# A change to a kernel

A Trainium2 kernel in raw Bass. Each change is traced through the code before it is run; then its result is given, and at the end why.

## The inputs

From the reference program:

~~~python
kernel_name = 'mk_flamingo_gated_d4_seqx_r8_3ce2c0'
~~~

The reference program's inputs, by name, type and shape:

~~~text
x: float32 [16, 128, 256]
fside_S2_0: float32 [128]
ctx_2048: float32 [16, 128, 256]
mask_BxS2_ik0: int32 [16, 128]
mask_BxSxS2_ff0: float32 [16, 128, 128]
g_xattn: float32 [4]
g_ffn: float32 [4]
L0_xattn_k: float32 [16, 256]
L0_ffn_gate_w: float32 [256, 32]
L0_ffn_w_gate: float32 [32, 256, 96]
L0_ffn_w_up: float32 [32, 256, 96]
L0_ffn_w_down: float32 [32, 96, 256]
L1_xattn_Wq: float32 [256, 256]
L1_xattn_bq: float32 [256]
L1_xattn_Wk: float32 [256, 256]
L1_xattn_bk: float32 [256]
L1_xattn_Wv: float32 [256, 256]
L1_xattn_bv: float32 [256]
L1_xattn_Wo: float32 [256, 256]
L1_xattn_bo: float32 [256]
L1_xattn_ln_gamma: float32 [256]
L1_xattn_ln_beta: float32 [256]
L1_xattn_residual_scale: float32 []
L1_ffn_W_gate: float32 [16, 256]
L1_ffn_W_qkv: float32 [768, 256]
L2_xattn_wq: float32 [256, 2048]
L2_xattn_wk: float32 [256, 512]
L2_xattn_wv: float32 [256, 512]
L2_xattn_wo: float32 [2048, 256]
L2_xattn_wk_ctx: float32 [256, 512]
L2_xattn_wv_ctx: float32 [256, 512]
L2_xattn_q_norm_w: float32 [128]
L2_xattn_k_norm_w: float32 [128]
L2_ffn_gate_w: float32 [1024, 256]
L2_ffn_gate_b: float32 [1024]
L2_ffn_val_w: float32 [1024, 256]
L2_ffn_val_b: float32 [1024]
L2_ffn_out_w: float32 [256, 1024]
L2_ffn_out_b: float32 [256]
L3_xattn_wq: float32 [256, 256]
L3_xattn_bq: float32 [256]
L3_xattn_wk: float32 [256, 256]
L3_xattn_bk: float32 [256]
L3_xattn_wv: float32 [256, 256]
L3_xattn_bv: float32 [256]
L3_xattn_wo: float32 [256, 256]
L3_xattn_bo: float32 [256]
L3_ffn_w12: float32 [8, 256, 256]
L3_ffn_w3: float32 [8, 256, 128]
L3_ffn_router_w: float32 [8, 256]
L3_ffn_expert_bias: float32 [8]
L3_ffn_sw1: float32 [1024, 256]
L3_ffn_sw2: float32 [1024, 256]
L3_ffn_sw3: float32 [256, 1024]
~~~

## The kernel

This version passes the check below. Parts that the changes do not touch are left out, as marked.

~~~python
from contextlib import ExitStack
import concourse.bass as bass
import numpy as np
from concourse import mybir
ALU = mybir.AluOpType
ACT = mybir.ActivationFunctionType
AX = mybir.AxisListType
F32 = mybir.dt.float32
BF16 = mybir.dt.bfloat16
I32 = mybir.dt.int32
U16 = mybir.dt.uint16
B, P, C = 16, 128, 256
# ... lines 13 to 22 left out
class Chain:
    def __init__(self, eng, sem, per):
        self.eng, self.sem, self.per, self.base, self.n = eng, sem, per, None, per
    def turn(self, b):
        assert self.n == self.per, (self.sem, self.n, self.per)
# ... lines 28 to 45 left out
def hold(eng, sem, v, spare):
    eng.wait_ge(sem, v)
    eng.sem_inc(spare, 1)
# ... lines 49 to 523 left out
def phase_gating0(nc, D, G):
    NE, TOPK, SB = L0["NE"], L0["TOPK"], L0["SB"]
    CAP = 2 * (B * P * TOPK // NE)
    FLOOR = -3.0e38
    with Phase(nc, "gate0") as ph:
# ... lines 529 to 543 left out
        def turned(b):
            if b < SB:
                return xT[b % 4][:]
            return G["xnT"][:, :, (b - SB) * P:(b - SB + 1) * P]
# ... lines 548 to 557 left out
        def _(pe):
            def turn(b):
                pe.wait_ge(nm.xn_ready, b + 1)
                if b >= 2:
                    pe.wait_ge(xT_ready, b - 1)
                for k in range(KC):
                    last = pe.transpose(pT[b % 2][:, k * P:(k + 1) * P], nm.xn[b][:, k * P:(k + 1) * P], G["ident"][:])
                last.then_inc(xT_ps, 1)
            def scores(b):
                pe.wait_ge(xT_ready, b + 1)
                if b >= 2:
                    pe.wait_ge(steps, 2 * (b - 1))
                for k in range(KC):
                    last = pe.matmul(logit(b), lhsT=turned(b)[:, k, :], rhs=G["l0_gate_w"][:, k, :],
                                     start=(k == 0), stop=(k == KC - 1))
                last.then_inc(logits, 1)
            pe.wait_ge(*G["loaded"]["gate"])
            turn(0)
            for b in range(1, B):
                turn(b)
                scores(b - 1)
            scores(B - 1)
            pe.wait_ge(const_in, 48)
            pe.wait_ge(masks, 1)
            picked = chosen[:].rearrange("p b e -> p (b e)")
            pe.matmul(pR[:], lhsT=lower[:], rhs=picked, start=True, stop=True)
            for d in range(1, B):
                pe.matmul(pR[:, d * NE:], lhsT=onesb[:], rhs=picked[:, 0:(B - d) * NE], start=False, stop=True,
                          skip_group_check=True)
            for b in range(SB):
                last = pe.matmul(pC[:, 0:NE], lhsT=onesb[:], rhs=chosen[:, b, :], start=(b == 0), stop=(b == SB - 1))
            last.then_inc(ranks, 1)
        @block.scalar
        def _(act):
            for b in range(B):
                act.wait_ge(xT_ps, b + 1)
                if 4 <= b < SB:
                    act.wait_ge(logits, b - 3)
                act.activation(turned(b), pT[b % 2][:, 0:C].rearrange("p (k t) -> p k t", k=KC),
                               ACT.Copy).then_inc(xT_ready, 1)
            act.wait_ge(steps, 2 * B + 2)
            act.activation(probs[:], probs[:], ACT.Exp).then_inc(exp_done, 1)
        @block.vector
        def _(dve):
            ch = Chain(dve, steps, 2 * B + 13)
            ch.turn(0)
            def best(b):
                dve.wait_ge(logits, b + 1)
                ch(dve.max(top[:, b, :], logit(b)))
                ch(dve.match_replace(replaced[:, b, :], top[:, b, :], logit(b), FLOOR))
            nm.statistics(dve, 0)
            nm.statistics(dve, 1)
            for b in range(B):
                if b % nm.GROUP == 1 and b // nm.GROUP + 2 < B // nm.GROUP:
                    nm.statistics(dve, b // nm.GROUP + 2)
                if b >= SB + len(nm.ring):
                    dve.wait_ge(xT_ps, b - len(nm.ring) + 1)
                nm.normalise(dve, b)
                if b >= 3:
                    best(b - 3)
            for b in range(B - 3, B):
                best(b)
            dve.tensor_scalar(chosen[:], replaced[:], FLOOR, None, ALU.is_equal).then_inc(masks, 1)
            for t in range(2):
                L = pL[t][:, 0:B // 2 * NE].rearrange("p (b e) -> p b e", e=NE)
                ch(dve.tensor_tensor(probs[:, t::2, :], L, top[:, t::2, 0:1].to_broadcast([P, B // 2, NE]),
                                     ALU.subtract))
            dve.wait_ge(masks, 1)
            dve.wait_ge(ranks, 1)
            ch(dve.tensor_scalar(need[:], pC[:, 0:NE], 1.0 / P, 63.5 / P, ALU.mult, ALU.add))
            ch(dve.tensor_scalar(need[:], need[:], ROUND, -ROUND, ALU.add, ALU.add))
            ch(dve.tensor_tensor(prod[:], need[:].unsqueeze(1).to_broadcast([P, NE, NE]),
                                 below[:].rearrange("p (e f) -> p e f", e=NE), ALU.mult))
            ch(dve.tensor_reduce(offs[:], prod[:], AX.X, ALU.add))
            R = pR[:].rearrange("p (b e) -> p b e", e=NE)
            ch(dve.scalar_tensor_tensor(slot[:], R[:, 0:SB, :], 1.0, offs[:].unsqueeze(1).to_broadcast([P, SB, NE]),
                                        ALU.add, ALU.add))
            ch(dve.tensor_tensor(slot[:], slot[:], chosen[:, 0:SB, :], ALU.mult))
            ch(dve.scalar_tensor_tensor(until[:], need[:], float(P), offs[:], ALU.mult, ALU.add))
            dve.wait_ge(exp_done, 1)
            ch(dve.tensor_tensor(probs[:], probs[:], chosen[:], ALU.mult))
            ch(dve.tensor_reduce(red[:], probs[:], AX.X, ALU.add))
# ... lines 640 to 646 stand in the diff
    CH, NC, KT, EC = 384, 8, 3, 4
    XR, YR, GR = 6, 3, 2
    early, late = range(SB, SB + L0["EARLY"]), range(SB + L0["EARLY"], B)
    items = ([("dense", b, c) for b in early for c in range(NC)] + [("routed", j, 0) for j in range(NT)]
             + [("dense", b, c) for b in late for c in range(NC)])
    Q, R0 = len(items), len(early) * NC
    R1 = R0 + NT
    turns = []
    for q in range(Q + 1):
        if R0 <= q + 2 < R1:
            turns.append(("routed", q + 2 - R0))
        if 0 < q:
            turns.append(("hidden", q - 1))
    at = {t: i for i, t in enumerate(turns)}
    outs = {}
    for kind, i, c in items:
        outs.setdefault((kind, i), len(outs))
# ... lines 664 to 671 stand in the diff
        pG, pU, pT, pO = ([ph.ps(f"{n}{i}") for i in range(2)] for n in ("pG", "pU", "pT", "pO"))
        act_g, hid, hidw = ([ph.sb(f"{n}{i}", [P, CH]) for i in range(2)] for n in ("act_g", "hid", "hidw"))
        hT = [ph.sb(f"hT{i}", [P, KT, P]) for i in range(2)]
        xg = [ph.sb(f"xg{i}", [P, C]) for i in range(XR)]
        xgT = [ph.sb(f"xgT{i}", [P, KC, P]) for i in range(2)]
        y = [ph.sb(f"y{i}", [P, C]) for i in range(YR)]
        yk_all = ph.sb("yk", [P, GR, TOPK * C])
        yk = [yk_all[:, i, :].rearrange("p (k c) -> p k c", k=TOPK) for i in range(GR)]
        slots, slot_i = ph.sb("slots", [P, SB, TOPK]), ph.sb("slot_i", [P, SB, TOPK], I32)
        weight, match = ph.sb("weight", [P, SB, TOPK]), ph.sb("match", [P, TOPK, NE])
        starts = ph.sb("starts", [1, NT])
        passed = yk_all[0:1, :, :].rearrange("p g c -> p (g c)")[:, 0:NT * NE].rearrange("p (j e) -> p j e", e=NE)
        owner, owner_i = ph.sb("owner", [1, NT]), ph.sb("owner_i", [1, NT], I32)
        dx, dy, slot, w_all, xnT = G["route_x"], G["route_y"], G["slot"], G["w_all"], G["xnT"]
        (const_in, steps, slotted, owners, turned, turn_read, gu_ps, silu_done, gated, ready, down_done, out_read,
         scattered, combined) = (
            ph.sem(n) for n in ("const_in", "steps", "slotted", "owners", "turned", "turn_read", "gu_ps", "silu_done",
                                "gated", "ready", "down_done", "out_read", "scattered", "combined"))
        xg_in, y_out = [ph.sem(f"xg_in{i}") for i in range(XR)], [ph.sem(f"y_out{i}") for i in range(YR)]
        yk_in = [ph.sem(f"yk_in{i}") for i in range(GR)]
        lanes = LaneSums(ph, D, G)
        block = ph.block()
        @block.sync
        def _(sp):
            def load(j):
                sp.dma_start(xg[j % XR][:], dx[j * P:(j + 1) * P, :]).then_inc(xg_in[j % XR], 16)
            sp.dma_start(starts[:], D["c_starts0"].unsqueeze(0)).then_inc(const_in, 16)
            lanes_early = len(early) * NC // 3
            lanes.load(sp, 0)
            lanes.load(sp, 1)
            for n in range(2, lanes_early + 1):
                lanes.load(sp, n)
            sp.wait_ge(scattered, 16 * TOPK * SB)
            for j in range(XR):
                load(j)
            for j in range(4):
                sp.wait_ge(turned, at["routed", j] + 1)
                load(j + XR)
            for j in range(NT):
                if j + 4 + XR < NT:
                    sp.wait_ge(turned, at["routed", j + 4] + 1)
                    load(j + 4 + XR)
                sp.wait_ge(out_read, outs["routed", j] + 1)
                sp.dma_start(dy[j * P:(j + 1) * P, :], y[j % YR][:]).then_inc(y_out[j % YR], 16)
            for n in range(lanes_early + 1, lanes_early + 3):
                lanes.load(sp, n)
            sp.wait_ge(down_done, R1)
            sp.wait_ge(combined, 1)
            G["load"](sp, "small")
            for n in range(lanes_early + 3, B):
                lanes.load(sp, n)
        @block.gpsimd
        def _(pool):
            pool.wait_ge(*G["zeroed"])
# ... lines 726 to 732 stand in the diff
                pool.wait_ge(y_out[r], 16 * len(range(r, NT, YR)))
            for b in range(SB):
# ... lines 735 to 740 stand in the diff
        @block.tensor
        def _(pe):
            pe.wait_ge(*G["loaded"]["moe"])
            expert = {}
            def place(t):
                if t >= 2:
                    pe.wait_ge(turn_read, t - 1)
                return pT[t % 2]
            def turn_routed(j):
                bank = place(at["routed", j])
                pe.wait_ge(xg_in[j % XR], 16 * (j // XR + 1))
                for k in range(KC):
                    last = pe.transpose(bank[:, k * P:(k + 1) * P], xg[j % XR][:, k * P:(k + 1) * P], G["ident"][:])
                last.then_inc(turned, 1)
            def turn_hidden(q):
                bank = place(at["hidden", q])
                pe.wait_ge(ready, q + 1)
                if items[q][0] == "routed":
                    last = pe.transpose(bank[0:HID, 0:P], hidw[q % 2][:, 0:HID], G["ident"][:])
                else:
                    for k in range(KT):
                        last = pe.transpose(bank[:, k * P:(k + 1) * P], hidw[q % 2][:, k * P:(k + 1) * P],
                                            G["ident"][:])
                last.then_inc(turned, 1)
            def up(q):
                kind, i, c = items[q]
                if q >= 2:
                    pe.wait_ge(ready, q - 1)
                if kind == "dense":
                    for j, ps in enumerate((pG, pU)):
                        for k in range(KC):
                            w = W["e_gu"][:, k, :].rearrange("p (e t i) -> p e t i", t=2, i=HID)
                            last = pe.matmul(ps[q % 2][:, 0:CH].rearrange("p (e i) -> p e i", i=HID),
                                             lhsT=xnT[:, k, (i - SB) * P:(i - SB + 1) * P],
                                             rhs=w[:, c * EC:(c + 1) * EC, j, :], start=(k == 0), stop=(k == KC - 1))
                else:
                    if i == 0:
                        pe.wait_ge(owners, 1)
                        expert[0] = pe.value_load(owner_i[0:1, 0:1], min_val=0, max_val=NE - 1)
                    pe.wait_ge(turn_read, at["routed", i] + 1)
                    for k in range(KC):
                        last = pe.matmul(pG[q % 2][:, 0:2 * HID], lhsT=xgT[i % 2][:, k, :],
                                         rhs=W["e_gu"][:, k, bass.ds(expert[i] * 2 * HID, 2 * HID)], start=(k == 0),
                                         stop=(k == KC - 1))
                last.then_inc(gu_ps, 1)
                if kind == "routed" and i + 1 < NT:
                    expert[i + 1] = pe.value_load(owner_i[0:1, i + 1:i + 2], min_val=0, max_val=NE - 1)
            def down(q):
                kind, i, c = items[q]
                o = outs[kind, i]
                pe.wait_ge(turn_read, at["hidden", q] + 1)
                if c == 0 and o >= 2:
                    pe.wait_ge(out_read, o - 1)
                if kind == "dense":
                    for k in range(KT):
                        last = pe.matmul(pO[o % 2][:, 0:C], lhsT=hT[q % 2][:, k, :], rhs=W["e_down"][:, c * KT + k, :],
                                         start=(c == 0 and k == 0), stop=(c == NC - 1 and k == KT - 1))
                else:
                    w = W["e_downx"].rearrange("p k c -> p (k c)")[:, bass.ds(expert[i] * C, C)]
                    last = pe.matmul(pO[o % 2][:, 0:C], lhsT=hT[q % 2][0:HID, 0, :], rhs=w, start=True, stop=True)
                last.then_inc(down_done, 1)
            for q in range(Q + 2):
                if q < Q:
                    up(q)
                if R0 <= q + 2 < R1:
                    turn_routed(q + 2 - R0)
                if 0 < q <= Q:
                    turn_hidden(q - 1)
                if q >= 2:
                    down(q - 2)
        @block.scalar
        def _(act):
            def evict_routed(j):
                t = at["routed", j]
                act.wait_ge(turned, t + 1)
                if j >= 2:
                    act.wait_ge(gu_ps, R0 + j - 1)
                act.activation(xgT[j % 2][:].rearrange("p k t -> p (k t)"), pT[t % 2][:, 0:C],
                               ACT.Copy).then_inc(turn_read, 1)
            def evict_hidden(q):
                t = at["hidden", q]
                act.wait_ge(turned, t + 1)
                if q >= 2:
                    act.wait_ge(down_done, q - 1)
                if items[q][0] == "routed":
                    act.activation(hT[q % 2][0:HID, 0, :], pT[t % 2][0:HID, 0:P], ACT.Copy).then_inc(turn_read, 1)
                else:
                    act.activation(hT[q % 2][:].rearrange("p k t -> p (k t)"), pT[t % 2][:, 0:CH],
                                   ACT.Copy).then_inc(turn_read, 1)
            def silu(q):
                n = HID if items[q][0] == "routed" else CH
                act.wait_ge(gu_ps, q + 1)
                if q >= 2:
                    act.wait_ge(ready, q - 1)
                act.activation(act_g[q % 2][:, 0:n], pG[q % 2][:, 0:n], ACT.Silu).then_inc(silu_done, 1)
            for q in range(Q + 1):
                if q < Q:
                    silu(q)
                if R0 <= q + 2 < R1:
                    evict_routed(q + 2 - R0)
                if q > 0:
                    evict_hidden(q - 1)
        @block.vector
        def _(dve):
            ch = Chain(dve, steps, 256)
            ch.turn(0)
            def weigh(b):
                at_slot = slot[:, b, :].unsqueeze(1).to_broadcast([P, TOPK, NE])
                ch(dve.tensor_tensor(match[:], at_slot, bc(slots[:, b, :], NE), ALU.is_equal))
                ch(dve.tensor_tensor(match[:], match[:], w_all[:, b, :].unsqueeze(1).to_broadcast([P, TOPK, NE]),
                                     ALU.mult))
                ch(dve.tensor_reduce(weight[:, b, :], match[:], AX.X, ALU.add))
            def own():
                dve.wait_ge(const_in, 16)
                ch(dve.tensor_tensor(passed, bc(starts[:], NE),
                                     G["until"][0:1, :].unsqueeze(1).to_broadcast([1, NT, NE]), ALU.is_ge))
                ch(dve.tensor_reduce(owner[:], passed, AX.X, ALU.add))
                dve.tensor_scalar(owner_i[:], owner[:], float(NE - 1), None, ALU.min).then_inc(owners, 1)
            def multiply(q):
                kind, i, c = items[q]
                dve.wait_ge(silu_done, q + 1)
                if q >= 2:
                    dve.wait_ge(turned, at["hidden", q - 2] + 1)
                if kind == "routed":
                    dve.tensor_tensor(hidw[q % 2][:, 0:HID], act_g[q % 2][:, 0:HID], pG[q % 2][:, HID:2 * HID],
                                      ALU.mult).then_inc(ready, 1)
                else:
                    n = dense_q.index(q)
                    dve.tensor_tensor(hid[q % 2][:], act_g[q % 2][:], pU[q % 2][:, 0:CH], ALU.mult).then_inc(gated, 1)
                    dve.wait_ge(gated, n + 1)
                    dve.tensor_tensor(hidw[q % 2][:].rearrange("p (e i) -> p e i", i=HID),
                                      hid[q % 2][:].rearrange("p (e i) -> p e i", i=HID),
                                      bc(w_all[:, i, c * EC:(c + 1) * EC], HID), ALU.mult).then_inc(ready, 1)
            def finish(q):
                kind, i, c = items[q]
                if q != lastq[kind, i]:
                    return
                bank = pO[outs[kind, i] % 2][:, 0:C]
                dve.wait_ge(down_done, q + 1)
                if kind == "routed":
                    if i >= YR:
                        dve.wait_ge(y_out[i % YR], 16 * (i // YR))
                    dve.tensor_copy(y[i % YR][:], bank).then_inc(out_read, 1)
# ... lines 884 to 895 stand in the diff
            ch(ins)
            dve.tensor_scalar(slot_i[:], slots[:], -1.0, None, ALU.add).then_inc(slotted, 1)
            for q in range(Q + 5):
                if q < Q:
                    multiply(q)
                if q in weight_at:
                    weigh(weight_at[q])
                if q == R0 - 2:
                    ch(dve.tensor_scalar(weight[:], weight[:], G["tg"][:, 4:5], None, ALU.mult))
                if q == 1:
                    own()
                if 2 <= q <= Q + 1:
                    finish(q - 2)
# ... lines 909 to 915 stand in the diff
        self.G, self.ps_q, self.ps_k, self.kt, self.spread = G, ps_q, ps_k, k_tiles, spread
        self.rows_ready, self.turned_ps, self.ready = (ph.sem(n) for n in ("rows_ready", "turned_ps", "qk_ready"))
        self.blank, self.whole_read = ph.sem("blank"), ph.sem("whole_read")
        self.q = ph.sb("q_rows", [P, NH, SLOT])
        self.k = ph.sb("k_rows", [P, 4 * k_tiles, SLOT])
        if spread == "k":
            self.plain = [ph.sb(f"qT{i}", [P, 4, P]) for i in range(2)]
            self.blocks = [ph.sb(f"kT{i}", [P, k_tiles, 4, P]) for i in range(2)]
        else:
            self.plain = [ph.sb(f"kT{i}", [P, k_tiles, P]) for i in range(2)]
            self.blocks = [ph.sb(f"qT{i}", [P, 4, 4, P]) for i in range(2)]
    def clear_rows(self, pool):
        pool.memset(self.q[:], 0.0)
        pool.memset(self.k[:], 0.0).then_inc(self.rows_ready, 1)
    def clear_blocks(self, pool):
        for t in self.blocks:
            pool.memset(t[:], 0.0).then_inc(self.blank, 1)
    def tensor(self, pe, b):
        pe.wait_ge(self.rows_ready, b + 2)
        after(pe, self.ready, b)
        for m in range(4):
            pe.transpose(self.ps_q[:, m * P:(m + 1) * P], self.q[:, 4 * m:4 * m + 4, :].rearrange("p h d -> p (h d)"),
                         self.G["ident"][:])
        for m in range(self.kt):
            last = pe.transpose(self.ps_k[:, m * P:(m + 1) * P],
                                self.k[:, 4 * m:4 * m + 4, :].rearrange("p h d -> p (h d)"), self.G["ident"][:])
        last.then_inc(self.turned_ps, 1)
    def scalar(self, act, b, p):
        act.wait_ge(self.turned_ps, b + 1)
        if isinstance(b, int) and b == 0:
            act.wait_ge(self.blank, 2)
        k, q = self.ps_k[:, 0:self.kt * P], self.ps_q[:, 0:4 * P]
        whole, parts = (q, k) if self.spread == "k" else (k, q)
        act.activation(self.plain[p][:].rearrange("p m t -> p (m t)"), whole, ACT.Copy).then_inc(self.whole_read, 1)
        self.strip(act, p, parts, 0)
        self.strip(act, p, parts, 1)
    def strip(self, act, p, parts, s):
        r = slice(SLOT * s, SLOT * (s + 1))
        return act.activation(self.blocks[p][r, :, s, :], parts[r, :].rearrange("p (m t) -> p m t", t=P), ACT.Copy)
    def scalar_rest(self, act, b, p):
        parts = self.ps_k[:, 0:self.kt * P] if self.spread == "k" else self.ps_q[:, 0:4 * P]
        self.strip(act, p, parts, 2)
        self.strip(act, p, parts, 3).then_inc(self.ready, 1)
def project(pe, out, xT, w, cols=slice(None)):
    for k in range(KC):
        last = pe.matmul(out, lhsT=xT[:, k, :], rhs=w[:, k, cols], start=(k == 0), stop=(k == KC - 1))
    return last
def phase_l1_attention(nc, D, G):
    W = G["W"]
    with Phase(nc, "l1x") as ph:
        pT, pQK, pV, pTq, pTk = (ph.ps(n) for n in ("pT", "pQK", "pV", "pTq", "pTk"))
        pS = [ph.ps("pS0"), ph.ps("pS1")]
        pO = ph.ps("pO")
        nm = Norm(ph, G, pT)
        tq = Turned(ph, G, pTq, pTk, spread="q")
        cT = [ph.sb(f"cT{i}", [P, KC, P]) for i in range(2)]
        v = [ph.sb(f"v{i}", [P, NH, SLOT]) for i in range(2)]
        oT = ph.sb("oT", [P, 4 * P])
        sc = [ph.sb(f"sc{i}", [P, 4 * P]) for i in range(2)]
        ex = [ph.sb(f"ex{i}", [P, 4, P]) for i in range(2)]
        den, rec = ph.sb("den", [P, NH]), ph.sb("rec", [P, NH])
        att = ph.sb("att", [P, C])
        attT = ph.sb("attT", [P, KC, P])
        delta = ph.sb("delta", [P, C])
        zed = [ph.sb(f"zed{i}", [P, C]) for i in range(2)]
        stats, mv, rstd = ph.sb("stats", [P, 6]), ph.sb("mv", [P, 2]), ph.sb("rstd", [P, 1])
        bq, bo, gam, bet = (ph.sb(n, [P, C]) for n in ("bq", "bo", "gam", "bet"))
        rs = ph.sb("rs", [P, 1])
        mask_i = ph.sb("mask_i", [P, B], I32)
        upper = ph.sb("upper", [P, B])
        (mask_in, consts, cT_ready, qkv_ps, v_ready, sc_ps, clipped, exp_done, pv_done, oT_ready, back_ps, den_steps,
         att_ready, attT_ps, attT_ready, out_ps, delta_ready, stats1, stats2, rstd2, zed_ready, tail_pool) = (
            ph.sem(n) for n in ("mask_in", "consts", "cT_ready", "qkv_ps", "v_ready", "sc_ps", "clipped", "exp_done",
                                "pv_done", "oT_ready", "back_ps", "den_steps", "att_ready", "attT_ps", "attT_ready", "out_ps", "delta_ready",
                                "stats1", "stats2", "rstd2", "zed_ready", "tail_pool"))
        v_clear = ph.sem("v_clear")
        first_half = (("S0", 2), ("out", 4), ("stats", 0), ("qk", 1), ("V3", 3), ("oT", 3),
                      ("S1", 2), ("v", 1), ("V0", 2), ("rows", 1), ("S2", 2), ("normalise", 0), ("zed", 4),
                      ("turn", 1), ("back", 3), ("divide", 3), ("V1", 2), ("spread", 1), ("xT", 0))
        order = first_half + (("S3", 2), ("attT", 3), ("V2", 2))
# ... lines 996 to 1661 left out
def phase_l2(nc, D, G):
# ... lines 1663 to 1665 left out
    HID = 1024
    HT = HID // P
    with Phase(nc, "l2x") as ph:
# ... lines 1669 to 1697 left out
        def take(n):
            nonlocal room
            room += n
            assert room <= spent.shape[1]
            return spent[:, room - n:room]
        f_gate_b, f_val_b, f_out_b, f_gate, f_val = (take(n) for n in (HID, HID, C, HID, HID))
        f_hqT = take(HID // 2).bitcast(BF16).rearrange("p (k t) -> p k t", k=HT)
        f_qx_y = take(C)
        f_th = ph.sb("f_th", [P, HID])
        f_qx_q, f_qh_q = ph.sb("f_qx_q", [P, C], BF16), ph.sb("f_qh_q", [P, HID], BF16)
# ... lines 1708 to 1747 left out
        def half(j):
# ... lines 1749 to 1758 left out
        def _(pe):
# ... lines 1760 to 1839 left out
            def f_up(c, n):
# ... lines 1841 to 1847 left out
                project(pe, pF[:], f_xqT, w, half(n // 2)).then_inc(F["gv_ps"], 1)
# ... lines 1849 to 1942 left out
        def _(act):
# ... lines 1944 to 1983 left out
            def f_tanh(c, j):
                act.wait_ge(F["gv_read"], 4 * c + 2 * j + 1)
                after(act, F["qh_steps"], 4 * c)
                act.activation(f_th[:, half(j)], f_gate[:, half(j)], ACT.Tanh, scale=0.5).then_inc(F["tanh_done"], 1)
# ... lines 1988 to 2054 left out
        def _(pool):
# ... lines 2056 to 2066 left out
            def f_product(c, j):
                pool.wait_ge(F["gv_read"], 4 * c + 2 * j + 2)
                pool.tensor_tensor(f_val[:, half(j)], f_val[:, half(j)], f_gate[:, half(j)],
# ... lines 2070 to 2123 left out
        def _(dve):
# ... lines 2125 to 2215 left out
            def f_evict(c, p, n):
# ... lines 2217 to 2223 left out
                dve.scalar_tensor_tensor(dst[:, half(j)], pF[:], f_step[p][:, n % 2:n % 2 + 1], rows[:, half(j)],
                                         ALU.mult, ALU.add).then_inc(F["gv_read"], 1)
            def f_hidden(c, j):
                dve.wait_ge(F["tanh_done"], 2 * c + j + 1)
                dve.wait_ge(F["prod_done"], 2 * c + j + 1)
                dve.scalar_tensor_tensor(f_th[:, half(j)], f_th[:, half(j)], 1.0, f_val[:, half(j)], ALU.add,
# ... lines 2230 to 2315 left out
def phase_l3_ffn(nc, D, G, out):
    NE, TOPK, CH, NC = 8, 2, 256, 4
    NT = (B * P * TOPK + NE * (P - 1)) // P
    EARLY, PACE0 = 10, 10
    FLOOR, XR, YR, GR = -3.0e38, 8, 3, 4
    items = ([("shared", b, c) for b in range(EARLY) for c in range(NC)] + [("routed", j, 0) for j in range(NT)]
             + [("shared", b, c) for b in range(EARLY, B) for c in range(NC)])
    Q, R0 = len(items), EARLY * NC
    R1 = R0 + NT
# ... lines 2325 to 2327 left out
    for q in range(Q + 1):
        if R0 <= q + 2 < R1:
# ... lines 2330 to 2338 left out
    with Phase(nc, "l3f") as ph:
# ... lines 2340 to 2347 left out
        sel, selb = ph.sb("sel", [P, TOPK, B * NE]), ph.sb("selb", [P, B * NE], BF16)
        red, slot = ph.sb("red", [P, B]), ph.sb("slot", [P, B * NE])
        need, offs, until = (ph.sb(n, [P, NE]) for n in ("need", "offs", "until"))
        prod = ph.sb("prod", [P, TOPK, B * NE])
        slots, slot_i = ph.sb("slots", [P, TOPK, B]), ph.sb("slot_i", [P, TOPK, B], I32)
        weight, total = ph.sb("weight", [P, TOPK, B]), ph.sb("total", [P, B])
# ... lines 2354 to 2359 left out
        yk = [ph.sb(f"yk{i}", [P, TOPK, C]) for i in range(GR)]
        dx, dy = G["route_x"], G["route_y"]
        W = G["W"]
        (const_in, logits, exp_done, steps, chosen, ranked, owners, slotted, turned, turn_read, gu_ps,
         silu_done, hid_done, down_done, out_read, scattered, combined, stored) = (
            ph.sem(n) for n in ("const_in", "logits", "exp_done", "steps", "chosen", "ranked", "owners",
                                "slotted", "turned", "turn_read", "gu_ps", "silu_done", "hid_done", "down_done",
                                "out_read", "scattered", "combined", "stored"))
        xg_in, y_out = [ph.sem(f"xg_in{i}") for i in range(XR)], [ph.sem(f"y_out{i}") for i in range(YR)]
        yk_in = [ph.sem(f"yk_in{i}") for i in range(GR)]
# ... lines 2370 to 2376 left out
        def _(sp):
# ... lines 2378 to 2385 left out
            sp.wait_ge(scattered, 16 * TOPK * B)
# ... lines 2387 to 2394 left out
            for b in range(B):
                sp.wait_ge(combined, b + 1)
# ... lines 2397 to 2399 left out
        def _(pool):
# ... lines 2401 to 2403 left out
            for b in range(B):
                for k in range(TOPK):
                    pool.wait_ge(gu_ps, PACE0 + 2 * (TOPK * b + k) // 3)
# ... lines 2407 to 2410 left out
            for b in range(B):
                if b >= GR:
                    pool.wait_ge(combined, b - GR + 1)
                pool.wait_ge(gu_ps, min(R1 + 1 + 3 * b // 2, Q))
                for k in range(TOPK):
                    pool.indirect_dma_start(yk[b % GR][:, k, :], None, dy,
                                            bass.IndirectOffsetOnAxis(slot_i[:, k, b:b + 1], 0)
                                            ).then_inc(yk_in[b % GR], 16)
        @block.tensor
        def _(pe):
# ... lines 2421 to 2445 left out
            def up(q):
# ... lines 2447 to 2462 left out
                last.then_inc(gu_ps, 1)
# ... lines 2464 to 2497 left out
            for q in range(Q + 2):
                if q < Q:
                    up(q)
                if R0 <= q + 2 < R1:
                    turn_routed(q + 2 - R0)
                if 0 < q <= Q:
# ... lines 2504 to 2514 left out
        def _(act):
# ... lines 2516 to 2520 left out
            def evict_routed(j):
                t = at["routed", j]
                act.wait_ge(turned, t + 1)
                if j >= 2:
                    act.wait_ge(gu_ps, R0 + j - 1)
# ... lines 2526 to 2534 left out
            def silu(q):
                _, n = sources(q)
                act.wait_ge(gu_ps, q + 1)
# ... lines 2538 to 2542 left out
            for q in range(Q + 1):
                if q < Q:
                    silu(q)
                if R0 <= q + 2 < R1:
# ... lines 2547 to 2556 left out
        def _(dve):
# ... lines 2558 to 2580 left out
            def route_slots():
# ... lines 2582 to 2591 left out
                ch(dve.tensor_tensor(prod[:], sel[:], slot[:].unsqueeze(1).to_broadcast([P, TOPK, n]), ALU.mult))
# ... lines 2593 to 2601 left out
            def route_weights():
                n = B * NE
                ch(dve.tensor_tensor(prod[:], sel[:], score[:].rearrange("p b e -> p (b e)").unsqueeze(1)
                                     .to_broadcast([P, TOPK, n]), ALU.mult))
# ... lines 2606 to 2609 left out
                ch(dve.scalar_tensor_tensor(weight[:], weight[:], G["tg"][:, 7:8],
                                            total[:].unsqueeze(1).to_broadcast([P, TOPK, B]), ALU.mult, ALU.mult))
# ... lines 2612 to 2631 left out
            def combine_at(b):
                return R1 + 4 + 3 * b // 2
            def combine(b):
                x = G["x_all"][:, b, :]
                assert lastq["shared", b] + 2 <= combine_at(b)
                dve.wait_ge(out_read, outs["shared", b] + 1)
                dve.wait_ge(yk_in[b % GR], 16 * TOPK * (b // GR + 1))
                ch(dve.scalar_tensor_tensor(x, yk[b % GR][:, 0, :], weight[:, 0, b:b + 1], x, ALU.mult, ALU.add))
                ch(dve.scalar_tensor_tensor(x, yk[b % GR][:, 1, :], weight[:, 1, b:b + 1], x, ALU.mult, ALU.add))
                dve.sem_inc(combined, 1)
# ... lines 2642 to 2649 left out
            for q in range(Q + 3):
                if q < Q:
# ... lines 2652 to 2666 left out
                if 2 <= q <= Q + 1:
                    finish(q - 2)
                for b in range(B):
                    if combine_at(b) == q:
                        combine(b)
def program(nc, D, out):
    with ExitStack() as top:
# ... lines 2674 to 2693 left out
        W["e_downx"] = small[0:L0["HID"], 64:64 + 32 * C].rearrange("p (k n) -> p k n", k=32)
        rows = P * L0["NT"]
# ... lines 2696 to 2716 left out
        def load(sp, what):
# ... lines 2718 to 2723 left out
            if what == "zero":
                sp.dma_start(G["route_x"].rearrange("(j p) c -> p j c", p=P),
                             D["c_zero"].unsqueeze(1).to_broadcast([P, L0["NT"], C])).then_inc(sems["zero"], 16)
# ... lines 2727 to 2736 left out
        with Phase(nc, "moe_data") as md:
            SB, NE = L0["SB"], L0["NE"]
            G["xn_kept"] = [md.sb(f"xn{b}", [P, C]) for b in range(SB)]
            G["xnT"], G["w_all"] = md.sb("xnT", [P, KC, (B - SB) * P]), md.sb("w_all", [P, B, NE])
            G["slot"] = md.sb("slot", [P, SB, NE])
# ... lines 2742 to 2766 left out
def constants():
# ... lines 2768 to 2770 left out
    half = np.outer(t.astype(np.float32), freq).astype(np.float32)
    angle = np.concatenate([half, half], axis=1)
    return {
# ... lines 2774 to 2790 left out
        "c_starts0": (P * np.arange(L0["NT"])).astype(np.float32),
# ... lines 2792 to 2848 left out
~~~

## The check

Each version is built for the chip and then run in the instruction-level simulator with its race detector on. The run must end, and the outputs must be finite and agree with the reference within bounds. A version can fail by a data race, a semaphore race, a deadlock, NaN or inf, wrong values, a read of memory that it has not written, or a refusal by the build. The simulator fills memory that was never written with NaN and refuses most reads of bytes that still belong to an earlier tile.

## Change 1, to the kernel above

~~~diff
--- before.py
+++ after.py
@@ -640,7 +640,7 @@
             ch(dve.reciprocal(rec[:], red[:]))
             ch(dve.tensor_tensor(probs[:], probs[:], bc(rec[:], NE), ALU.mult))
             dve.scalar_tensor_tensor(G["w_all"][:], R, float(CAP), probs[:], ALU.is_lt, ALU.mult)
-L0 = {"NE": 32, "TOPK": 8, "SB": 9, "EARLY": 4, "HID": 96}
+L0 = {"NE": 32, "TOPK": 8, "SB": 9, "EARLY": 3, "HID": 96}
 L0["NT"] = (L0["SB"] * P * L0["TOPK"] + L0["NE"] * (P - 1)) // P
 def phase_l0_ffn(nc, D, G):
     NE, TOPK, SB, NT, HID = L0["NE"], L0["TOPK"], L0["SB"], L0["NT"], L0["HID"]
@@ -664,8 +664,8 @@
     lastq = {(kind, i): q for q, (kind, i, c) in enumerate(items)}
     dense_q = [q for q, item in enumerate(items) if item[0] == "dense"]
     lane_at = {dense_q[3 * n + 2]: n for n in range(B)}
-    combine_at = {R1 + 4 + 5 * b // 2: b for b in range(SB)}
-    assert len(combine_at) == SB and max(combine_at) <= Q + 4
+    combine_at = {R1 + 5 + 3 * b + half: (b, half) for b in range(SB) for half in range(2)}
+    assert len(combine_at) == 2 * SB and max(combine_at) <= Q + 4
     weight_at = {2 + 2 * b: b for b in range(SB)}
     W = G["W"]
     with Phase(nc, "moe") as ph:
@@ -726,7 +726,7 @@
             pool.wait_ge(slotted, 1)
             for b in range(SB):
                 for k in range(TOPK):
-                    pool.wait_ge(gu_ps, 1 + 5 * (TOPK * b + k) // 12)
+                    pool.wait_ge(gu_ps, 1 + 11 * (TOPK * b + k) // 36)
                     pool.indirect_dma_start(dx, bass.IndirectOffsetOnAxis(slot_i[:, b, k:k + 1], 0), G["xn_kept"][b][:],
                                             None).then_inc(scattered, 16)
             for r in range(YR):
@@ -735,6 +735,7 @@
                 if b >= GR:
                     pool.wait_ge(combined, b - GR + 1)
                 for k in range(TOPK):
+                    pool.wait_ge(gu_ps, R1 + 3 * (TOPK * b + k) // 8)
                     pool.indirect_dma_start(yk[b % GR][:, k, :], None, dy,
                                             bass.IndirectOffsetOnAxis(slot_i[:, b, k:k + 1], 0)
                                             ).then_inc(yk_in[b % GR], 16)
@@ -884,12 +885,14 @@
                 else:
                     x = G["x_all"][:, i, :]
                     dve.scalar_tensor_tensor(x, bank, G["tg"][:, 4:5], x, ALU.mult, ALU.add).then_inc(out_read, 1)
-            def combine(b):
+            def combine(b, half):
                 x = G["x_all"][:, b, :]
-                dve.wait_ge(yk_in[b % GR], 16 * TOPK * (b // GR + 1))
-                for k in range(TOPK):
+                if half == 0:
+                    dve.wait_ge(yk_in[b % GR], 16 * TOPK * (b // GR + 1))
+                for k in range(half * TOPK // 2, (half + 1) * TOPK // 2):
                     ch(dve.scalar_tensor_tensor(x, yk[b % GR][:, k, :], weight[:, b, k:k + 1], x, ALU.mult, ALU.add))
-                dve.sem_inc(combined, 1)
+                if half == 1:
+                    dve.sem_inc(combined, 1)
             lanes.start(dve)
             for b in range(SB):
                 ins = dve.max(slots[:, b, :], slot[:, b, :])
@@ -909,7 +912,7 @@
                 if q in lane_at:
                     lanes.vector(dve, lane_at[q], lane_at[q] % 2)
                 if q in combine_at:
-                    combine(combine_at[q])
+                    combine(*combine_at[q])
             lanes.finish(dve)
 class Turned:
     def __init__(self, ph, G, ps_q, ps_k, k_tiles=4, spread="k"):
~~~

### Trace

**1. The hunks.**
- `"EARLY": 4` becomes 3. This moves `early`, `late`, `R0`, `R1`, `outs`, `lane_at` and `lanes_early`.
- `combine_at` gets two entries per block, `(b, half)`, and its assert counts 2·SB.
- Scatter pacing on `gu_ps` becomes `1 + 11 * (TOPK * b + k) // 36`.
- Each yk gather gains `wait_ge(gu_ps, R1 + 3 * (TOPK * b + k) // 8)` on the gpsimd queue.
- `combine(b, half)` does four of the eight adds; it waits on `yk_in` in half 0 and increments `combined` in half 1.
- The call unpacks the tuple.

**2. Constants.** NT = (9·128·8 + 32·127)//128 = 13280//128 = 103. `early` is blocks 9 to 11 and `late` 12 to 15. Q = 24 + 103 + 32 = 159, R0 = 24, R1 = 127 (formerly 32 and 135). The `combine_at` keys are 132 + 3b + half: 132, 133, 135, 136, ..., 156, 157. All 18 are distinct, and 157 ≤ Q + 4 = 163, so the assert holds. The DVE loop runs to 163 and reaches every key. `dense_q` keeps 56 entries and index 47 is the largest used. No tile changes size.

**3. Parities and accumulators.** The routed outs now begin at o = 3 instead of 4, so a routed tile uses the other pO bank. Does any line assume the old parity? `down` and `finish` both index `outs[kind, i] % 2`, and `if c == 0 and o >= 2: pe.wait_ge(out_read, o - 1)` follows o. `finish` increments `out_read` in item order, which is the o order. For o = 3 (q = 24) PE waits for 2, meaning o = 1 has been evicted from the same bank. `y[i % YR]` and `y_out` count by i, independent of o. The pG, hT and hidw slots go by q, and `xgT[j % 2]` waits `gu_ps` ≥ R0 + j − 1, the matmuls of j − 2. All of these follow the variables.

**4. Weights and owners.** `weight_at` puts the last weigh, b = 8, at q = 18. The scaling by `tg` is at q == R0 − 2 = 22, still after it. `own()` at q = 1 precedes `up(24)`, which waits `owners`. `passed` occupies 103·32 = 3296 of the 4096 elements in `yk_all`; it is used at q = 1, and the gathers overwrite it only after every y tile is stored, which descends from `owners`. The order is intact.

**5. Scatter pacing.** b = 0, k = 0 waits for 1; index 35 waits for 1 + 385//36 = 11; index 71 waits for 1 + 781//36 = 22. Could PE block before count 22? Its first need of routed data is `turn_routed(0)` in loop q = 22, issued after `up(22)`, when `gu_ps` reaches 23. So the pool releases the last scatter without PE passing that point. The old last value, 30, stood similarly under 31.

**6. Lane loads ahead of the scatter wait.** `lanes_early` = 24//3 = 8, so SP issues lanes 2 to 8 before `sp.wait_ge(scattered, ...)`. The body of `lanes.load` is left out. The printed calls, two loads up front and a `lane_at[q] % 2` slot, show two buffers, so load 8 reuses the slot of lane 6. Lane 6 runs at `dense_q[20]` = q 20. PE held at `turn_routed(0)` in loop 22 has issued `up(22)`, so DVE can perform `multiply(20)` and lane 6; `finish(18)` returns at once because 18 is not a last chunk. SP then reaches the xg loads. Lane 7, at q = 23, would lie beyond PE's block, but its slot is wanted only by load 9, issued after the y stores. The margin is two items, and nothing printed reaches past it.

**7. Late lane loads.** Load 9 needs slot 1 from lane 7 (q = 23); load 10 needs lane 8 at `dense_q[26]` = 129. Lane 9 runs at q = 132, lane 10 at 135, lane 11 at 138. SP reaches load 9 after the last y store, which needs the routed finish at DVE q = 128. Then SP waits for `combined` ≥ 1, now at q = 133, before loading "small" and lane 11, consumed at 138. Lanes 9 and 10, used around that point, are already issued ahead of the wait. There is no cycle. The "small" load overwrites `e_downx`; `sp.wait_ge(down_done, R1)` covers all routed down matmuls, since their count follows q.

**8. Gather pacing.** For b, k = 7 the wait is R1 + 3(8b + 7)//8 = R1 + 3b + 2: 129 at b = 0, 141 at b = 4, 153 at b = 8, all ≤ 159. DVE reaches `combine(b, 0)` at q = R1 + 5 + 3b after `multiply(q)`, which implies `gu_ps` ≥ R1 + 6 + 3b. Hence the pool's wait is met before DVE can be stuck there. For b ≥ 2 the pool also waits `combined` ≥ b − 1, given by half 1 of block b − 2 at q = R1 + 3b, before R1 + 5 + 3b. At b = 2 that is 133 against 138; at b = 8, 151 against 156. No cycle appears.

**9. Split combine.** Half 0 covers k = 0..3, half 1 covers 4..7; precedence gives `half * 8 // 2` = 0 or 4 and `(half+1)*8//2` = 4 or 8. Half 1 has no `yk_in` wait. Does anything order its reads of `yk`? Half 0 ran earlier on the same DVE queue and waited for 128·(b//2 + 1), all eight gathers; the sequencer does not pass that wait. The next writer of the slot, block b + 2, cannot start until `combined`, incremented only in half 1. Thus `yk_in` also carries only one block's increments at a time, which matters because the Trainium skill states that partial counts from overlapping DMAs can satisfy a wait early.

**10. The running x.** Between the halves DVE performs `multiply` and `finish`. `finish` writes `x_all` for dense i ≥ 9 only; combine writes b ≤ 8. Each add passes through `ch`. The Trainium skill says same-engine read-after-write needs a semaphore; the body of `Chain.__call__` is left out, but the same `ch` links consecutive adds to x and its total call count is unchanged at 103. `combined` follows the last `ch` as before. The order of additions into x is k = 0..7, so rounding is unchanged.

**11. Weighing.** No cycle, unordered access or changed sum was found. The riskiest new access is half 1's read of `yk`, closed by half 0's wait together with `if half == 1: dve.sem_inc(combined, 1)`. The residual risk is the unseen lane-sum class, whose load 8 now has a tighter margin. The forecast is that the version passes.

Verdict before the run: it passes the check (chance of passing: 87 in 100).

### Result

The version passed the check. It also gave the right result on a Trainium2 chip.

## Why change 1 passed

A near version deadlocked:

~~~text
DeadlockException: Deadlock detected!
simulate(): machine quiescent with 10 timeline(s) still parked — deadlock:
  Core 0: PE waits for SP, SP waits for PL, PL waits for PE.
  The program has branches, so an instruction said to be still to come may never run.
  Core 0: PE is stuck at I-2845 (Matmult, kernel.py:753): moe_xg_in0 (Sem126) is 0 and must be >= 16. SP I-1581 (DMACopy, kernel.py:697) would add 16, but SP is stuck at it; 17 more instructions would add to it.
[cut]
~~~

From that version to this one (the hunks that bear on the fault; 4 others are left out):

~~~diff
--- before.py
+++ after.py
@@ -727,5 +727,5 @@
             for b in range(SB):
                 for k in range(TOPK):
-                    pool.wait_ge(gu_ps, 1 + (TOPK * b + k) // 3)
+                    pool.wait_ge(gu_ps, 1 + 11 * (TOPK * b + k) // 36)
                     pool.indirect_dma_start(dx, bass.IndirectOffsetOnAxis(slot_i[:, b, k:k + 1], 0), G["xn_kept"][b][:],
                                             None).then_inc(scattered, 16)
~~~

The likeliest break was the cycle closed by the scatter pacing. SP loads no `xg` tile before `sp.wait_ge(scattered, 16 * TOPK * SB)`, which is 1152. PE needs the first tile in `turn_routed(0)`, in loop q = R0 − 2 = 22, after `up(22)`. There `gu_ps` can reach 23 and no more, so every scatter pacing wait must ask for at most 23. `1 + 11 * (TOPK * b + k) // 36` asks for 22 at its last index, 71.

The near version has `1 + (TOPK * b + k) // 3`, which asks for 24 at indices 69 to 71 (b = 8, k = 5 to 7). At most 69 scatters are issued, so `scattered` stops at or below 1104. Its message fits: PE is stuck at I-2845 with `moe_xg_in0` at 0, SP is stuck at I-1581, "SP waits for PL, PL waits for PE". The message does not print the semaphores of the last two waits; they are likely `scattered` and `gu_ps`. The rule that decides comes from the code: a count awaited before PE's blocking point must be one that PE produces before it.

The split combine is sound too: half 0 waits for all eight gathers, and `combined` rises only in half 1.

The trace in hindsight. The forecast was right. Step 5 decided it: last scatter wait 22, against 23 available after `up(22)`, which is exactly the bound the near version exceeds by one. Steps 8 and 9 close the new gather pacing and the split: the waits end at 153 of 159, and the slot is released only after half 1. Steps 6 and 7 rested partly on the left-out `lanes.load`, and step 10 on the left-out `Chain.__call__`. The pass settles the doubt about load 8 for the version run; it does not show how much margin remains.

To carry over. When a change moves the point where one engine first blocks, such as a smaller `EARLY`, recompute the last value of each pacing wait that feeds that point and compare it with the count produced before the block; here one too many stops all three queues.
